# Sign masks written into an F32R view of the x ring, and the matmul operand taken from there

A Trainium2 kernel in raw Bass, reviewed for correctness before it was run.

## The reference

~~~python
import numpy as np
import jax
import jax.numpy as jnp
def _softmax(x, axis=-1):
    return jax.nn.softmax(x, axis=axis)
def _gelu(x):
    return jax.nn.gelu(x, approximate=True)
def _silu(x):
    return jax.nn.silu(x)
def _sigmoid(x):
    return jax.nn.sigmoid(x)
def _layernorm(x, axis=-1, eps=1e-05):
    m = jnp.mean(x, axis=axis, keepdims=True)
    v = jnp.var(x, axis=axis, keepdims=True)
    return (x - m) / jnp.sqrt(v + eps)
def _scatter_add(tgt, idx, src, axis=0):
    return tgt.at[idx].add(src)
def _segment_sum(src, seg, n):
    return jax.ops.segment_sum(src, seg, n)
kernel_name = 'mk_rec_standalone_d1_rec_r8_ec5f32'
def setup_inputs(seed: int=0):
    np.random.seed(seed)
    _w = jnp.asarray
    def _rec_inputs():
        import jax
        import jax.numpy as jnp
        _rk = jax.random.key(seed)
        r_x0 = jax.random.bernoulli(jax.random.fold_in(_rk, 1), 1e-05, (1024, 12500)).astype(jnp.float32)
        r_x1 = jax.random.bernoulli(jax.random.fold_in(_rk, 2), 2e-05, (1024, 6250)).astype(jnp.float32)
        r_x2 = jax.random.bernoulli(jax.random.fold_in(_rk, 3), 5e-05, (1024, 2500)).astype(jnp.float32)
        r_x3 = jax.random.bernoulli(jax.random.fold_in(_rk, 4), 0.0001, (1024, 1250)).astype(jnp.float32)
        r_x4 = jax.random.bernoulli(jax.random.fold_in(_rk, 5), 0.0002, (1024, 625)).astype(jnp.float32)
        r_x5 = jax.random.bernoulli(jax.random.fold_in(_rk, 6), 0.0005, (1024, 250)).astype(jnp.float32)
        r_x6 = jax.random.bernoulli(jax.random.fold_in(_rk, 7), 0.001, (1024, 1000)).astype(jnp.float32)
        r_x7 = jax.random.bernoulli(jax.random.fold_in(_rk, 8), 0.002, (1024, 500)).astype(jnp.float32)
        r_x8 = jax.random.bernoulli(jax.random.fold_in(_rk, 9), 0.005, (1024, 200)).astype(jnp.float32)
        r_x9 = jax.random.bernoulli(jax.random.fold_in(_rk, 10), 0.01, (1024, 100)).astype(jnp.float32)
        return (r_x0, r_x1, r_x2, r_x3, r_x4, r_x5, r_x6, r_x7, r_x8, r_x9)
    r_x0, r_x1, r_x2, r_x3, r_x4, r_x5, r_x6, r_x7, r_x8, r_x9 = _rec_inputs()
    def _L0_rec_setup():
        import jax, jax.numpy as jnp
        import numpy as np
        VOCABS = [12500, 6250, 2500, 1250, 625, 250, 1000, 500, 200, 100]
        BATCH = 1024
        EMB_DIM = 64
        key = jax.random.key(seed)
        inp = {}
        for i, v in enumerate(VOCABS):
            key, k_idx, k_w = jax.random.split(key, 3)
            idx = jax.random.randint(k_idx, (BATCH,), 0, v)
            inp[f'x{i}'] = jax.nn.one_hot(idx, v, dtype=jnp.float32)
            inp[f'w{i}'] = jax.random.normal(k_w, (v, EMB_DIM), dtype=jnp.float32) * 0.05
        return inp
    _L0_rec_all = _L0_rec_setup()
    _L0_rec_in = {k: v for k, v in _L0_rec_all.items() if k in ('w0', 'w1', 'w2', 'w3', 'w4', 'w5', 'w6', 'w7', 'w8', 'w9')}
    del _L0_rec_all
    return {'r_x0': r_x0, 'r_x1': r_x1, 'r_x2': r_x2, 'r_x3': r_x3, 'r_x4': r_x4, 'r_x5': r_x5, 'r_x6': r_x6, 'r_x7': r_x7, 'r_x8': r_x8, 'r_x9': r_x9, 'L0_rec_w0': _L0_rec_in['w0'], 'L0_rec_w1': _L0_rec_in['w1'], 'L0_rec_w2': _L0_rec_in['w2'], 'L0_rec_w3': _L0_rec_in['w3'], 'L0_rec_w4': _L0_rec_in['w4'], 'L0_rec_w5': _L0_rec_in['w5'], 'L0_rec_w6': _L0_rec_in['w6'], 'L0_rec_w7': _L0_rec_in['w7'], 'L0_rec_w8': _L0_rec_in['w8'], 'L0_rec_w9': _L0_rec_in['w9']}
def reference(r_x0, r_x1, r_x2, r_x3, r_x4, r_x5, r_x6, r_x7, r_x8, r_x9, L0_rec_w0, L0_rec_w1, L0_rec_w2, L0_rec_w3, L0_rec_w4, L0_rec_w5, L0_rec_w6, L0_rec_w7, L0_rec_w8, L0_rec_w9):
    import jax
    import jax.numpy as jnp
    def _L0_rec_ref(x0, x1, x2, x3, x4, x5, x6, x7, x8, x9, w0, w1, w2, w3, w4, w5, w6, w7, w8, w9):
        import jax, jax.numpy as jnp
        import numpy as np
        VOCABS = [12500, 6250, 2500, 1250, 625, 250, 1000, 500, 200, 100]
        BATCH = 1024
        EMB_DIM = 64
        xs = [x0, x1, x2, x3, x4, x5, x6, x7, x8, x9]
        ws = [w0, w1, w2, w3, w4, w5, w6, w7, w8, w9]
        embs = [jnp.dot(x, w) for x, w in zip(xs, ws)]
        emb_sum = embs[0]
        q_emb = jnp.dot(xs[0] ** 2, ws[0] ** 2)
        for i in range(1, len(xs)):
            emb_sum = emb_sum + embs[i]
            q_emb = q_emb + jnp.dot(xs[i] ** 2, ws[i] ** 2)
        fm_ans = 0.5 * (emb_sum ** 2 - q_emb)
        return jnp.concatenate([fm_ans] + embs, axis=-1)
    y = _L0_rec_ref(r_x0, r_x1, r_x2, r_x3, r_x4, r_x5, r_x6, r_x7, r_x8, r_x9, L0_rec_w0, L0_rec_w1, L0_rec_w2, L0_rec_w3, L0_rec_w4, L0_rec_w5, L0_rec_w6, L0_rec_w7, L0_rec_w8, L0_rec_w9)
    return y
_drawn_inputs = setup_inputs
def setup_inputs(seed=0):
    import zlib
    import numpy as np
    out = dict(_drawn_inputs(seed))
    spreads = {}
    factors = {}
    for name, (base, spread) in spreads.items():
        noise = np.random.default_rng([zlib.crc32(name.encode()), seed]).standard_normal(out[name].shape)
        drawn = base * np.exp(spread * noise) if base else spread * noise
        out[name] = jnp.asarray(drawn.astype(out[name].dtype))
    for name, factor in factors.items():
        out[name] = (out[name] * factor).astype(out[name].dtype)
    return out
~~~

## The kernel before

This version passed the check below.

~~~python
from contextlib import ExitStack
import concourse.bass as bass
from concourse import mybir
ALU = mybir.AluOpType
ACT = mybir.ActivationFunctionType
F32 = mybir.dt.float32
F32R = mybir.dt.float32r
U32 = mybir.dt.uint32
U8 = mybir.dt.uint8
BF16 = mybir.dt.bfloat16
I32 = mybir.dt.int32
P = 128
D = 64
BATCH = 1024
NB = BATCH // P
HALF = BATCH // 2
VOCABS = [12500, 6250, 2500, 1250, 625, 250, 1000, 500, 200, 100]
NT = len(VOCABS)
TILES = [-(-v // P) for v in VOCABS]
TAIL = [-(-(v - P * (tiles - 1)) // 16) * 16 if tiles > 1 else P for v, tiles in zip(VOCABS, TILES)]
H = "halves"
FULL = [2, 2, 2, 2]
ORDER = [
    (8, [[1, 1]]),
    (9, [[1]]),
    (5, [[1, 1]]),
    (4, [[2, 2, 1]]),
    (7, [[2, 1, 1]]),
    (3, [[2, 2, 2], [2, 1, 1]]),
    (1, [FULL] * 6 + [[1]]),
    (6, [[2, 2, 2, 1, 1]]),
    (0, [FULL] * 12 + [[1, 1]]),
    (2, [FULL, [2, 1, 1, 1, 1], [1, 1, 1, 1, H]]),
]
LAST = ORDER[-1][0]
CHUNK = max(FULL)
GROUP = sum(FULL)
LOAD = 4
RING = 20
LANDS = 16
SETS = 5
WHOLES = 3
PAIRS = 4
AHEAD = 3
COPY_AFTER, TURN_AFTER, TAKE_AFTER = 1, 2, 4
PROBE = 1.0 + 2.0 ** -20
class Chunk:
    def __init__(self, k, table, tile, n, at, half=None):
        self.k, self.table, self.tile, self.n, self.at = k, table, tile, n, at
        self.halves = (0, 1) if half is None else (half,)
        self.first, self.width = (half or 0) * HALF, len(self.halves) * HALF
        self.tail = tile + n == TILES[table]
        self.group = self.count = None
class Load:
    def __init__(self, i, table, tile, n, first, width, at):
        self.i, self.table, self.tile, self.n, self.at = i, table, tile, n, at
        self.first, self.width, self.length = first, width, n * width
        self.tail = tile + n == TILES[table]
        self.land, self.turn = i % LANDS, i // LANDS
class Count:
    def __init__(self, c, loads, chunks):
        self.c, self.loads, self.chunks = c, loads, chunks
        self.at, self.length = loads[0].at, sum(load.length for load in loads)
        for chunk in chunks:
            chunk.count = self
class Group:
    def __init__(self, g, place, table, tile, sizes, k):
        self.g, self.place, self.table, self.tile = g, place, table, tile
        self.whole, self.pair = g % WHOLES, g % PAIRS
        self.chunks, at = [], 0
        for n in sizes:
            if n == H:
                n = 2
                for half in range(2):
                    self.chunks.append(Chunk(k + len(self.chunks), table, tile + at, 1, at, half))
            else:
                self.chunks.append(Chunk(k + len(self.chunks), table, tile + at, n, at))
            at += n
        for chunk in self.chunks:
            chunk.group = self
        self.tiles, self.end = at, k + len(self.chunks)
        self.before = P - TAIL[table] if tile + at == TILES[table] > 1 else 0
        self.loads = 1 + (self.tiles > 1) + 1 if self.before else 1
def plan():
    groups, k = [], 0
    for n, (table, lists) in enumerate(ORDER):
        tile = 0
        for sizes in lists:
            groups.append(Group(len(groups), n, table, tile, sizes, k))
            k, tile = groups[-1].end, tile + groups[-1].tiles
        assert tile == TILES[table] and lists[-1][-1] == (H if table == LAST else 1)
    return groups
GROUPS = plan()
CHUNKS = [chunk for group in GROUPS for chunk in group.chunks]
NGROUPS, NCHUNKS = len(GROUPS), len(CHUNKS)
def plan_counts():
    lists = []
    for group in GROUPS:
        joined = []
        for chunk in group.chunks:
            most = 2 if group.table == LAST else LOAD
            if joined and (chunk.tail or sum(c.n for c in joined) + chunk.n > most or
                           len(chunk.halves) < len(joined[0].halves)):
                lists.append(joined)
                joined = []
            joined.append(chunk)
        lists.append(joined)
    loads, counts, at = [], [], 0
    for chunks in lists:
        one = chunks[0]
        if len(one.halves) == 1:
            parts = [(one.tile, 1), (one.tile + 1, 1)]
        elif one.table == LAST:
            parts = [(chunk.tile, chunk.n) for chunk in chunks]
        else:
            parts = [(one.tile, sum(chunk.n for chunk in chunks))]
        length = sum(n for _, n in parts) * BATCH
        at = 0 if at + length > RING * BATCH else at
        own = []
        for first in range(0, BATCH, one.width):
            for i, (tile, n) in enumerate(parts):
                here = at + first + sum(m for _, m in parts[:i]) * BATCH
                own.append(Load(len(loads) + len(own), one.table, tile, n, first, one.width, here))
        at += length
        counts.append(Count(len(counts), own, chunks))
        place = own[0].at
        for chunk in chunks:
            chunk.place, place = place, place + chunk.n * chunk.width
            chunk.load = max((load for load in own if load.at < place), key=lambda load: load.at)
        for load in own:
            load.count = counts[-1]
        loads += own
    counts[-1].loads.sort(key=lambda load: load.at)
    for load in loads:
        had = [other.count for other in loads[:load.i] if other.land == load.land or
               other.at < load.at + load.length and load.at < other.at + other.length]
        load.free = max([count.c + 1 for count in had] + [0])
    return loads, counts
LOADS, COUNTS = plan_counts()
FINAL = COUNTS.pop()
NCOUNTS = len(COUNTS)
BEGIN = [min(g.chunks[0].k for g in GROUPS if g.place == n) for n in range(NT)]
END = [max(g.end for g in GROUPS if g.place == n) for n in range(NT)]
W_LOADS = [sum(other.loads for other in GROUPS[:group.g + 1] if other.whole == group.whole)
           for group in GROUPS]
FLAG_MAX = P * sum(TILES) * BATCH
def due(k, after):
    return [n for n in range(NT - 1) if min(END[n] - 1 + after, NCHUNKS - 1) == k]
def rec_kernel(nc, xs, ws, out):
    x_dram = [x[0:P * (n - 1)].rearrange("(p t) b -> p (t b)", p=P) if n > 1 else None
              for n, x in zip(TILES, xs)]
    x_end = [x[max(P * (n - 2) + rows, 0):P * (n - 1) + rows] for n, rows, x in zip(TILES, TAIL, xs)]
    w_dram = [w.rearrange("(p t) d -> p (t d)", p=P) for w in ws]
    with ExitStack() as ctx:
        def sb(name, shape, dt):
            return ctx.enter_context(nc.sbuf_tensor(name, shape, dt))
        def sem(name):
            return ctx.enter_context(nc.semaphore(name))
        sums = ctx.enter_context(nc.psum_tensor("sums", [P, NB, 512], F32))
        x_ring = sb("x_ring", [P, RING * BATCH], F32)
        is_set = [sb(f"is_set{i}", [P, CHUNK * BATCH], F32R) for i in range(SETS)]
        is_one = [sb(f"is_one{i}", [P, LOAD * BATCH], U8) for i in range(2)]
        one_counts = sb("one_counts", [P, NCOUNTS], F32)
        set_counts = sb("set_counts", [P, NCHUNKS + 1], F32)
        one_sum = sb("one_sum", [P, 1], F32)
        set_sum = sb("set_sum", [P, 1], F32)
        odd_sum = sb("odd_sum", [P, 1], F32)
        inexact = sb("inexact", [P, 1], F32)
        minus_ones = sb("minus_ones", [P, 1], BF16)
        flag_sum = sb("flag_sum", [1, 1], F32)
        odd_flag = sb("odd_flag", [1, 1], I32)
        ones = sb("ones", [P, 1], F32)
        identity = sb("identity", [P, P], F32)
        probe = sb("probe", [P, 1], F32)
        probe_high = sb("probe_high", [P, 1], F32R)
        whole = [sb(f"whole{i}", [P, 2, GROUP, D], F32) for i in range(WHOLES)]
        high = [sb(f"high{i}", [P, GROUP, 2 * D], F32R) for i in range(PAIRS)]
        low = [sb(f"low{i}", [P, GROUP, 2 * D], F32R) for i in range(PAIRS)]
        turned = [sb(f"turned{i}", [P, BATCH], F32) for i in range(2)]
        total = sb("total", [P, BATCH], F32)
        weight = sb("weight", [P, 1], F32)
        results = sb("results", [P, NT + 1, NB, D], F32)
        w_landed = [sem(f"w_landed{i}") for i in range(WHOLES)]
        x_landed = [sem(f"x_landed{s}") for s in range(LANDS)]
        x_multiplied = sem("x_multiplied")
        ones_counted = sem("ones_counted")
        set_counted = sem("set_counted")
        squared = sem("squared")
        high_ready = sem("high_ready")
        probe_ready = sem("probe_ready")
        parts_ready = sem("parts_ready")
        constants = sem("constants")
        unit_ready = sem("unit_ready")
        sums_copied = sem("sums_copied")
        sums_turned = sem("sums_turned")
        emb_copied = sem("emb_copied")
        added = sem("added")
        total_turned = sem("total_turned")
        total_weighted = sem("total_weighted")
        squared_sum = sem("squared_sum")
        fm_ready = sem("fm_ready")
        sums_counted = sem("sums_counted")
        pieces_ready = sem("pieces_ready")
        half_multiplied = sem("half_multiplied")
        masked = sem("masked")
        flag_added = sem("flag_added")
        odd_summed = sem("odd_summed")
        flag_ready = sem("flag_ready")
        stored = sem("stored")
        gx_landed = sem("gx_landed")
        gw_landed = sem("gw_landed")
        gz_landed = sem("gz_landed")
        gx_ready = sem("gx_ready")
        g_multiplied = sem("g_multiplied")
        g_added = sem("g_added")
        g_chain = sem("g_chain")
        g_done = sem("g_done")
        block = ctx.enter_context(nc.Block())
        def in_ring(at, length):
            return x_ring[:, at:at + length]
        def upper(words):
            return words.bitcast(BF16).rearrange("p (e h) -> p e h", h=2)[:, :, 1]
        def part_of(group, part):
            return part[group.pair][:, 0:group.tiles, :].rearrange("p t (m d) -> p m t d", m=2)
        def summing(n, half):
            return 2 * (n % 2) + half
        def turning(n):
            return sums[:, 4 + n % 2, :].rearrange("p (b d) -> p b d", d=D)
        turned_total = sums[:, 6:8, :].rearrange("p a (b m d) -> p (a b) m d", m=2, d=D)
        last_ones = is_one[NCOUNTS % 2][:, :].bitcast(BF16)
        flag_terms = turned[(NT - 1) % 2][0:1, 0:HALF]
        pieces = results[:, 0, :, :].rearrange("p b d -> p (b d)")[:, 0:6 * D].rearrange(
            "p (i e) -> p i e", i=3)
        halves = (slice(0, NB // 2), slice(NB // 2, NB))
        half_squared = turned[NT % 2][:, 0:NB * D].rearrange("p (b d) -> p b d", d=D)
        g_total = in_ring(2 * BATCH, 2 * NB * D).rearrange("p (b m d) -> p b m d", m=2, d=D)
        g_weights = in_ring(4 * BATCH, 2 * D).rearrange("p (m d) -> p m d", m=2)
        @block.sync
        def _(sp):
            free = 0
            for load in LOADS:
                if load.free > free:
                    free = load.free
                    sp.wait_ge(ones_counted, free)
                    sp.wait_ge(set_counted, COUNTS[free - 1].chunks[-1].k + 1)
                at = load.tile * BATCH + load.first
                sp.dma_start(in_ring(load.at, load.length),
                             x_end[load.table][:, load.first:load.first + load.width] if load.tail else
                             x_dram[load.table][:, at:at + load.length]
                             ).then_inc(x_landed[load.land], 16)
            for n, (t, _) in enumerate(ORDER[:-1]):
                sp.wait_ge(emb_copied, n + 1)
                sp.dma_start(out[t + 1], results[:, t + 1, :, :]).then_inc(stored, 16)
            for half, blocks in enumerate(halves):
                sp.wait_ge(fm_ready, half + 1)
                sp.dma_start(out[0][:, blocks, :], results[:, 0, blocks, :]).then_inc(stored, 16)
            sp.wait_ge(flag_ready, 1)
            odd = sp.value_load(odd_flag[0:1, 0:1], min_val=0, max_val=FLAG_MAX)
            sp.wait_ge(stored, 16 * (NT + 2))
            with sp.If(odd != 0):
                base = zeros = 0
                for t in range(NT):
                    end, rows = TILES[t] - 1, TAIL[t]
                    if end:
                        with sp.Fori(0, end) as i:
                            sp.wait_ge(g_multiplied, base + i + 1)
                            sp.dma_start(in_ring(0, BATCH), x_dram[t][:, bass.ds(i * BATCH, BATCH)]
                                         ).then_inc(gx_landed, 16)
                            sp.dma_start(g_weights[:, 0, :], w_dram[t][:, bass.ds(i * D, D)]
                                         ).then_inc(gw_landed, 16)
                    sp.wait_ge(g_multiplied, base + end + 1)
                    sp.dma_start(in_ring(0, BATCH), x_end[t]).then_inc(gx_landed, 16)
                    w_end, before = w_dram[t][:, end * D:TILES[t] * D], P - rows if end else 0
                    if before:
                        sp.dma_start(g_weights[0:before, 0, :], w_end[rows:P]).then_inc(gz_landed, 16)
                        zeros += 1
                        sp.wait_ge(gz_landed, 16 * zeros)
                    sp.dma_start(g_weights[before:P, 0, :], w_end[0:P - before]).then_inc(gw_landed, 16)
                    base += TILES[t]
                sp.wait_ge(g_done, 1)
                for n in range(NT + 1):
                    sp.dma_start(out[n], results[:, n, :, :]).then_inc(stored, 16)
                sp.wait_ge(stored, 16 * (NT + 2) + 16 * (NT + 1))
        @block.scalar
        def _(act):
            def load_w(group):
                if group.g >= WHOLES:
                    act.wait_ge(parts_ready, group.g - WHOLES + 1)
                at, w, landed = group.tile * D, w_dram[group.table], w_landed[group.whole]
                straight = group.tiles - 1 if group.before else group.tiles
                if straight:
                    act.dma_start(whole[group.whole][:, 0, 0:straight, :], w[:, at:at + straight * D]
                                  ).then_inc(landed, 16)
                if group.before:
                    before, rows = group.before, P - group.before
                    end = whole[group.whole][:, 0, straight, :]
                    w_end = w[:, at + straight * D:at + group.tiles * D]
                    act.dma_start(end[before:P], w_end[0:rows]).then_inc(landed, 16)
                    act.dma_start(end[0:before], w_end[rows:P]).then_inc(landed, 16)
            def square(group):
                act.wait_ge(w_landed[group.whole], 16 * W_LOADS[group.g])
                w = whole[group.whole][:, :, 0:group.tiles, :]
                nc.scalar.activation(w[:, 1], w[:, 0], ACT.Square).then_inc(squared, 1)
            def count_set(chunk):
                act.wait_ge(x_landed[chunk.load.land], 16 * (chunk.load.turn + 1))
                if chunk.k >= SETS:
                    act.wait_ge(x_multiplied, chunk.k - SETS + 1)
                length = chunk.n * chunk.width
                nc.scalar.activation(
                    is_set[chunk.k % SETS][:, 0:length], in_ring(chunk.place, length).bitcast(U32),
                    ACT.Sign, accum_out=set_counts[:, chunk.k:chunk.k + 1]).then_inc(set_counted, 1)
            def copy_sums(n):
                act.wait_ge(x_multiplied, END[n])
                if n >= 2:
                    act.wait_ge(sums_turned, n - 1)
                    act.wait_ge(added, n - 1)
                at = summing(n, 0)
                nc.scalar.activation(turned[n % 2][:, :].rearrange("p (a b) -> p a b", a=2),
                                     sums[:, at:at + 2, :], ACT.Copy).then_inc(sums_copied, 1)
            def copy_emb(n, t):
                act.wait_ge(sums_turned, n + 1)
                nc.scalar.activation(results[:, t + 1, :, :], turning(n), ACT.Copy
                                     ).then_inc(emb_copied, 1)
            for group in GROUPS[:AHEAD]:
                load_w(group)
            act.wait_ge(constants, 8)
            for group in GROUPS[:AHEAD - 1]:
                square(group)
            for group in GROUPS:
                for c, chunk in enumerate(group.chunks):
                    count_set(chunk)
                    if c == min(1, len(group.chunks) - 1):
                        if group.g + AHEAD < NGROUPS:
                            load_w(GROUPS[group.g + AHEAD])
                    if c == min(2, len(group.chunks) - 1) and group.g + AHEAD - 1 < NGROUPS:
                        square(GROUPS[group.g + AHEAD - 1])
                    for n in due(chunk.k, COPY_AFTER):
                        copy_sums(n)
                    for n in due(chunk.k, TAKE_AFTER):
                        copy_emb(n, ORDER[n][0])
            for load in FINAL.loads[2:]:
                act.wait_ge(x_landed[load.land], 16 * (load.turn + 1))
            act.wait_ge(x_multiplied, NCHUNKS - SETS + 1)
            nc.scalar.activation(is_set[NCHUNKS % SETS][:, 0:BATCH],
                                 in_ring(FINAL.at + BATCH, BATCH).bitcast(U32), ACT.Sign,
                                 accum_out=set_counts[:, NCHUNKS:]).then_inc(set_counted, 1)
            n = NT - 1
            act.wait_ge(sums_turned, n)
            for half, blocks in enumerate(halves):
                act.wait_ge(added, n + half + 1)
                nc.scalar.activation(turned[n % 2][:, half * HALF:(half + 1) * HALF],
                                     sums[:, summing(n, half), :], ACT.Copy).then_inc(sums_copied, 1)
                act.wait_ge(total_turned, half + 1)
                nc.scalar.activation(half_squared[:, blocks, :], turned_total[:, blocks, 0, :], ACT.Square,
                                     scale=0.5).then_inc(squared_sum, 1)
            act.wait_ge(sums_turned, NT)
            nc.scalar.activation(results[:, LAST + 1, :, :], turning(n), ACT.Copy).then_inc(emb_copied, 1)
            act.wait_ge(emb_copied, NT)
            act.dma_start(out[LAST + 1], results[:, LAST + 1, :, :]).then_inc(stored, 16)
            act.wait_ge(odd_summed, 1)
            nc.scalar.activation(flag_terms, sums[0:1, summing(NT - 2, 0), :], ACT.Copy,
                                 accum_out=flag_sum[:, :]).then_inc(flag_added, 1)
            act.wait_ge(flag_added, 1)
            nc.scalar.activation(odd_flag[:, :], flag_sum[:, :], ACT.Copy).then_inc(flag_ready, 1)
        @block.gpsimd
        def _(pool):
            pool.wait_ge(constants, 8)
            nc.gpsimd.affine_select(identity[:, :], identity[:, :], [[-1, P]], ALU.is_equal, 0.0, base=0,
                                    channel_multiplier=1).then_inc(unit_ready, 1)
            nc.gpsimd.tensor_copy(probe_high[:, :], probe[:, :]).then_inc(probe_ready, 1)
            def weigh():
                pool.wait_ge(added, NT - 1)
                nc.gpsimd.tensor_scalar(total[:, :], total[:, :], weight[:, 0:1], None, ALU.mult
                                        ).then_inc(total_weighted, 1)
            adds_after = {}
            for n in range(NT - 1):
                ready = min(END[n] - 1 + COPY_AFTER, NCHUNKS - 1)
                at = min(CHUNKS[ready].group.g + AHEAD - 1, NGROUPS - 1)
                adds_after[at] = adds_after.get(at, []) + [n]
            for group in GROUPS:
                g = group.g
                w, first = whole[group.whole][:, :, 0:group.tiles, :], part_of(group, high)
                pool.wait_ge(squared, g + 1)
                if g >= PAIRS:
                    pool.wait_ge(x_multiplied, GROUPS[g - PAIRS].end)
                if g == NGROUPS - 1:
                    nc.gpsimd.tensor_copy(pieces[:, 0, :].rearrange("p (m d) -> p m d", m=2),
                                          whole[group.whole][:, :, group.tiles - 1, :]
                                          ).then_inc(pieces_ready, 1)
                nc.gpsimd.tensor_copy(first, w).then_inc(high_ready, 1)
                pool.wait_ge(high_ready, g + 1)
                nc.gpsimd.tensor_tensor(part_of(group, low), w, first.bitcast(F32),
                                        ALU.subtract).then_inc(parts_ready, 1)
                if g == NGROUPS - 1:
                    for i in range(2):
                        pool.wait_ge(pieces_ready, i + 1)
                        nc.gpsimd.tensor_tensor(pieces[:, i + 1, :], pieces[:, i, :], upper(pieces[:, i, :]),
                                                ALU.subtract).then_inc(pieces_ready, 1)
                for n in adds_after.get(g, []):
                    pool.wait_ge(sums_copied, n + 1)
                    if n:
                        pool.wait_ge(added, n)
                        nc.gpsimd.tensor_tensor(total[:, :], total[:, :], turned[n % 2][:, :], ALU.add
                                                ).then_inc(added, 1)
                    else:
                        nc.gpsimd.tensor_copy(total[:, :], turned[n % 2][:, :]).then_inc(added, 1)
            weigh()
            for half in range(2):
                for load in FINAL.loads[2 * half:2 * half + 2]:
                    pool.wait_ge(x_landed[load.land], 16 * (load.turn + 1))
                pool.wait_ge(ones_counted, NCOUNTS - 1)
                nc.gpsimd.tensor_scalar(last_ones[:, half * BATCH:(half + 1) * BATCH],
                                        in_ring(FINAL.at + half * BATCH, BATCH), 1.0, None, ALU.is_equal
                                        ).then_inc(masked, 1)
        @block.tensor
        def _(pe):
            def multiply(chunk):
                group, n = chunk.group, chunk.group.place
                pe.wait_ge(set_counted, chunk.k + 1)
                if chunk.k == BEGIN[n] and n >= 2:
                    pe.wait_ge(sums_copied, n - 1)
                x = is_set[chunk.k % SETS]
                for t in range(chunk.n):
                    for part in (low, high):
                        w = part[group.pair][:, chunk.at + t, :]
                        first = chunk.k == BEGIN[n] and t == 0 and part is low
                        for half in chunk.halves:
                            at = t * chunk.width + half * HALF - chunk.first
                            last = nc.tensor.matmul(sums[:, summing(n, half), :], w,
                                                    x[:, at:at + HALF], start=first, stop=False,
                                                    skip_group_check=True)
                last.then_inc(x_multiplied, 1)
            def multiply_last(half):
                load = FINAL.loads[2 + half]
                pe.wait_ge(x_landed[load.land], 16 * (load.turn + 1))
                pe.wait_ge(pieces_ready, 3)
                for i in range(3):
                    last = nc.tensor.matmul(sums[:, summing(NT - 1, half), :], upper(pieces[:, i, :]),
                                            upper(in_ring(load.at, HALF)), start=False, stop=False,
                                            skip_group_check=True)
                return last
            def turn(n, blocks):
                for b in range(blocks.start, blocks.stop):
                    last = nc.tensor.transpose(turning(n)[:, b, :], turned[n % 2][0:D, b * P:(b + 1) * P],
                                               identity[0:D, 0:D])
                return last
            pe.wait_ge(constants, 8)
            pe.wait_ge(unit_ready, 1)
            for group in GROUPS:
                pe.wait_ge(parts_ready, group.g + 1)
                for chunk in group.chunks:
                    if chunk.k == NCHUNKS - 1:
                        multiply_last(0).then_inc(half_multiplied, 1)
                        multiply_last(1)
                    multiply(chunk)
                    for n in due(chunk.k, TURN_AFTER):
                        pe.wait_ge(sums_copied, n + 1)
                        if n >= 2:
                            pe.wait_ge(emb_copied, n - 1)
                        turn(n, slice(0, NB)).then_inc(sums_turned, 1)
            n = NT - 1
            for half, blocks in enumerate(halves):
                pe.wait_ge(added, n + half + 1)
                for b in range(blocks.start, blocks.stop):
                    last = nc.tensor.transpose(turned_total[:, b, :, :], total[:, b * P:(b + 1) * P],
                                               identity[:, :])
                last.then_inc(total_turned, 1)
            pe.wait_ge(emb_copied, n - 1)
            for half, blocks in enumerate(halves):
                pe.wait_ge(sums_copied, n + half + 1)
                last = turn(n, blocks)
            last.then_inc(sums_turned, 1)
            flag = sums[0:1, summing(NT - 2, 0), :]
            for i in range(4):
                pe.wait_ge(masked, i // 2 + 1)
                nc.tensor.matmul(flag, minus_ones[:, :], last_ones[:, i * HALF:(i + 1) * HALF], start=i == 0,
                                 stop=False, skip_group_check=True)
            pe.wait_ge(sums_counted, 4)
            nc.tensor.matmul(flag[:, 0:1], inexact[:, :], ones[:, 0:1], start=False, stop=False,
                             skip_group_check=True)
            nc.tensor.matmul(flag[:, 0:1], odd_sum[:, :], ones[:, 0:1], start=False, stop=True,
                             skip_group_check=True).then_inc(odd_summed, 1)
            pe.wait_ge(flag_ready, 1)
            odd = pe.value_load(odd_flag[0:1, 0:1], min_val=0, max_val=FLAG_MAX)
            with pe.If(odd != 0):
                with pe.Fori(0, sum(TILES)) as i:
                    pe.wait_ge(gx_landed, 16 * (i + 1))
                    pe.wait_ge(gw_landed, 16 * (i + 1))
                    pe.wait_ge(gx_ready, 2 * (i + 1))
                    for b in range(NB):
                        block_b = slice(b * P, (b + 1) * P)
                        nc.tensor.matmul(sums[:, b, 0:D], in_ring(0, BATCH)[:, block_b],
                                         g_weights[:, 0, :], start=True, stop=True,
                                         skip_group_check=True)
                        last = nc.tensor.matmul(sums[:, b, D:2 * D], in_ring(BATCH, BATCH)[:, block_b],
                                                g_weights[:, 1, :], start=False, stop=True,
                                                skip_group_check=True)
                    last.then_inc(g_multiplied, 1)
        @block.vector
        def _(dve):
            nc.vector.memset(ones[:, :], 1.0).then_inc(constants, 1)
            nc.vector.memset(identity[:, :], 1.0).then_inc(constants, 1)
            nc.vector.memset(minus_ones[:, :], -1.0).then_inc(constants, 1)
            nc.vector.memset(probe[:, :], PROBE).then_inc(constants, 1)
            nc.vector.memset(weight[0:D, :], 1.0).then_inc(constants, 1)
            nc.vector.memset(weight[D:, :], 0.5).then_inc(constants, 1)
            nc.vector.memset(one_counts[:, :], 0.0).then_inc(constants, 1)
            nc.vector.memset(set_counts[:, :], 0.0).then_inc(constants, 1)
            dve.wait_ge(constants, 8)
            def count_ones(at, length, c):
                if c >= 2:
                    dve.wait_ge(ones_counted, c - 1)
                nc.vector.tensor_scalar(
                    is_one[c % 2][:, 0:length], in_ring(at, length), 1.0, None, ALU.is_equal, ALU.add,
                    accum_out=one_counts[:, c:c + 1]).then_inc(ones_counted, 1)
            dve.wait_ge(probe_ready, 1)
            nc.vector.tensor_scalar(inexact[:, :], probe_high[:, :].bitcast(F32), 1.0, None, ALU.not_equal
                                    ).then_inc(sums_counted, 1)
            for count in COUNTS:
                for load in count.loads:
                    dve.wait_ge(x_landed[load.land], 16 * (load.turn + 1))
                count_ones(count.at, count.length, count.c)
            n = NT - 1
            dve.wait_ge(total_weighted, 1)
            for half in range(2):
                if half == 0:
                    dve.wait_ge(half_multiplied, 1)
                else:
                    dve.wait_ge(x_multiplied, NCHUNKS)
                at = slice(half * HALF, (half + 1) * HALF)
                nc.vector.scalar_tensor_tensor(out=total[:, at], in0=sums[:, summing(n, half), :],
                                               scalar=weight[:, 0:1], in1=total[:, at], op0=ALU.mult,
                                               op1=ALU.add).then_inc(added, 1)
                if half == 0:
                    dve.wait_ge(ones_counted, NCOUNTS)
                    nc.vector.tensor_reduce(one_sum[:, :], one_counts[:, :], mybir.AxisListType.X, ALU.add
                                            ).then_inc(sums_counted, 1)
            dve.wait_ge(set_counted, NCHUNKS + 1)
            nc.vector.tensor_reduce(set_sum[:, :], set_counts[:, :], mybir.AxisListType.X, ALU.add
                                    ).then_inc(sums_counted, 1)
            dve.wait_ge(sums_counted, 3)
            nc.vector.tensor_tensor(odd_sum[:, :], set_sum[:, :], one_sum[:, :], ALU.subtract
                                    ).then_inc(sums_counted, 1)
            for half, blocks in enumerate(halves):
                dve.wait_ge(squared_sum, half + 1)
                nc.vector.scalar_tensor_tensor(out=results[:, 0, blocks, :], in0=half_squared[:, blocks, :],
                                               scalar=2.0, in1=turned_total[:, blocks, 1, :],
                                               op0=ALU.mult, op1=ALU.subtract).then_inc(fm_ready, 1)
            dve.wait_ge(flag_ready, 1)
            odd = dve.value_load(odd_flag[0:1, 0:1], min_val=0, max_val=FLAG_MAX)
            with dve.If(odd != 0):
                steps = [0]
                def g_link(ins):
                    ins.then_inc(g_chain, 1)
                    steps[0] += 1
                    dve.wait_ge(g_chain, steps[0])
                emb_sum, q_total, fm = g_total[:, :, 0, :], g_total[:, :, 1, :], results[:, 0, :, :]
                dve.wait_ge(stored, 16 * (NT + 2))
                nc.vector.nop().then_inc(g_multiplied, 1)
                g_link(nc.vector.memset(g_total[:, :, :, :], 0.0))
                base = 0
                for t in range(NT):
                    emb = results[:, t + 1, :, :]
                    g_link(nc.vector.memset(emb, 0.0))
                    def add_tile(i):
                        dve.wait_ge(gx_landed, 16 * (base + i + 1))
                        dve.wait_ge(gw_landed, 16 * (base + i + 1))
                        x, w = in_ring(0, BATCH), g_weights[:, 0, :]
                        nc.vector.tensor_tensor(in_ring(BATCH, BATCH), x, x, ALU.mult
                                                ).then_inc(gx_ready, 1)
                        nc.vector.tensor_tensor(g_weights[:, 1, :], w, w, ALU.mult).then_inc(gx_ready, 1)
                        dve.wait_ge(g_multiplied, base + i + 2)
                        nc.vector.tensor_tensor(emb, emb, sums[:, :, 0:D], ALU.add)
                        nc.vector.tensor_tensor(q_total, q_total, sums[:, :, D:2 * D], ALU.add
                                                ).then_inc(g_added, 1)
                        dve.wait_ge(g_added, base + i + 1)
                    if TILES[t] > 1:
                        with dve.Fori(0, TILES[t] - 1) as i:
                            add_tile(i)
                    add_tile(TILES[t] - 1)
                    base += TILES[t]
                    g_link(nc.vector.tensor_tensor(emb_sum, emb_sum, emb, ALU.add))
                g_link(nc.vector.tensor_tensor(fm, emb_sum, emb_sum, ALU.mult))
                g_link(nc.vector.tensor_tensor(fm, fm, q_total, ALU.subtract))
                nc.vector.tensor_scalar(fm, fm, 0.5, None, ALU.mult).then_inc(g_done, 1)
def kernel(**inputs):
    import numpy as _np
    import concourse.bacc as _bacc
    from concourse.bass_utils import run_bass_kernel_spmd as _run
    nc = _bacc.Bacc("TRN2", target_bir_lowering=False, num_devices=1)
    arrays, xs, ws = {}, [], []
    for i, (tiles, rows) in enumerate(zip(TILES, TAIL)):
        x, w = _np.asarray(inputs[f"r_x{i}"]), _np.asarray(inputs[f"L0_rec_w{i}"])
        full = P * (tiles - 1)
        x = _np.pad(x.T, ((0, full + rows - VOCABS[i]), (0, 0)))
        w = _np.pad(w, ((0, full + P - VOCABS[i]), (0, 0)))
        w = _np.concatenate([w[:full].reshape(P, tiles - 1, D), w[full:].reshape(P, 1, D)], 1)
        for name, a, aps in ((f"in_x{i}_dram", x, xs), (f"in_w{i}_dram", w.reshape(P * tiles, D), ws)):
            a = _np.ascontiguousarray(a)
            arrays[name] = a
            aps.append(nc.dram_tensor(name, a.shape, F32, kind="ExternalInput").ap())
    out = nc.dram_tensor("out_0_dram", (NT + 1, P, NB, D), F32, kind="ExternalOutput").ap()
    rec_kernel(nc, xs, ws, out)
    r = _run(nc, [arrays], core_ids=[0])
    got = r.results[0]["out_0_dram"]
    return _np.ascontiguousarray(got.transpose(2, 1, 0, 3).reshape(BATCH, (NT + 1) * D))
~~~

## The change

The change stops copying each chunk's 0/1 mask into a separate `is_set` buffer. It declares an F32R tensor `x_set` of the ring's size and closes it at once, so that `x_ring` is placed on the same bytes. ScalarE then turns each chunk into its Sign mask in place, and TensorE multiplies straight from the ring. This keeps the operand dtype float32r and removes the five-deep mask rotation from the main path.

~~~diff
--- before.py
+++ after.py
@@ -156,8 +156,10 @@
             return ctx.enter_context(nc.sbuf_tensor(name, shape, dt))
         def sem(name):
             return ctx.enter_context(nc.semaphore(name))
         sums = ctx.enter_context(nc.psum_tensor("sums", [P, NB, 512], F32))
+        with nc.sbuf_tensor("x_set", [P, RING * BATCH], F32R) as x_set:
+            pass
         x_ring = sb("x_ring", [P, RING * BATCH], F32)
         is_set = [sb(f"is_set{i}", [P, CHUNK * BATCH], F32R) for i in range(SETS)]
         is_one = [sb(f"is_one{i}", [P, LOAD * BATCH], U8) for i in range(2)]
         one_counts = sb("one_counts", [P, NCOUNTS], F32)
@@ -306,9 +308,9 @@
                 if chunk.k >= SETS:
                     act.wait_ge(x_multiplied, chunk.k - SETS + 1)
                 length = chunk.n * chunk.width
                 nc.scalar.activation(
-                    is_set[chunk.k % SETS][:, 0:length], in_ring(chunk.place, length).bitcast(U32),
+                    x_set[:, chunk.place:chunk.place+length], in_ring(chunk.place, length).bitcast(U32),
                     ACT.Sign, accum_out=set_counts[:, chunk.k:chunk.k + 1]).then_inc(set_counted, 1)
             def copy_sums(n):
                 act.wait_ge(x_multiplied, END[n])
                 if n >= 2:
@@ -426,9 +428,9 @@
                         first = chunk.k == BEGIN[n] and t == 0 and part is low
                         for half in chunk.halves:
                             at = t * chunk.width + half * HALF - chunk.first
                             last = nc.tensor.matmul(sums[:, summing(n, half), :], w,
-                                                    x[:, at:at + HALF], start=first, stop=False,
+                                                    x_set[:, chunk.place+at:chunk.place+at+HALF], start=first, stop=False,
                                                     skip_group_check=True)
                 last.then_inc(x_multiplied, 1)
             def multiply_last(half):
                 load = FINAL.loads[2 + half]
~~~

## The check

The check is the build for the chip, then a run in the instruction-level simulator with its race detector on. The run must end, and the outputs must be finite and agree with the reference within bounds. The ways it can end:

A. it passes
B. a data race: two accesses to the same memory (SBUF, PSUM or DRAM) that nothing orders, a PSUM bank conflict among them
C. a semaphore race: a wait that different increments can meet, or an increment or clear that is not ordered with a wait and can change what the wait sees
D. deadlock or hang: instructions wait on each other for ever, whether the build finds the cycle, the simulator stops, or the run times out
E. NaN or inf turns up in an output or on the way
F. wrong values: finite, but they differ from the reference by more than the check allows
G. a read of memory that was never written or still holds another tile's data, or an access out of bounds
H. the build refuses the kernel: no space, an operand or instruction that the hardware rules do not allow, or a check of the builder such as low-precision accumulation
I. the chip stops the program with an error

## The review, before the run

**Aliasing.** `with nc.sbuf_tensor("x_set", [P, RING * BATCH], F32R) as x_set: pass` releases 20·1024·4 = 81,920 bytes per partition. `x_ring`, allocated next with the same size, takes the same address. `x_set[:, a:b]` and `in_ring(a, b - a)` are then the same bytes, so there are two new accesses: ScalarE writes it, and every user of the ring must be ordered against that; TensorE reads it for the mask product, and every writer of the ring must be ordered against that.

**ScalarE write against VectorE read (least trusted).** `count_set` now writes `x_set[:, chunk.place:chunk.place+length]` after waiting on `x_landed` and, from chunk 5 on, on `x_multiplied`. `count_ones` reads `in_ring(at, length)` after waiting on `x_landed` and, from its third call, on its own `ones_counted`.
- Neither waits for the other. ScalarE never waits on `ones_counted`, and the count loop never waits on `set_counted`.
- For chunk 0, both are released by `x_landed[0] >= 16`, and both touch columns 0–1023. In the old code both were reads, so no order was needed.
- The check also loses meaning. If Sign runs first, VectorE counts the mask rather than the data, and a nonzero input other than 1.0 is missed.

**DMA refill against TensorE read.** SP reuses ring space after `sp.wait_ge(ones_counted, free)` and `sp.wait_ge(set_counted, COUNTS[free - 1].chunks[-1].k + 1)`. That was enough while the matmul read `is_set`.
- The first ten counts take ring tiles 0, 1, 2, 3, 4, 5–8, 9, 10–12, 13 and 14–17.
- The next count needs four tiles, wraps to 0–3, and gets `free = 4`. SP therefore waits for `ones_counted >= 4` and `set_counted >= 4`.
- TensorE's `multiply` of chunk 3 reads tile 3 after `set_counted >= 4`, the same event, plus `parts_ready`.
- Chunks below 5 have no `x_multiplied` wait in ScalarE's `count_set`, so even chunks 2 and 3 may be unmultiplied when the DMA overwrites them.
- Later, `x_multiplied >= k - 4` still leaves the newest four masks plus the current one unprotected. SP needs an `x_multiplied` wait and has none.

**Final chunk.** Pool's `last_ones` comparison reads `in_ring(FINAL.at + half * BATCH, BATCH)` after `x_landed` and `ones_counted`. ScalarE writes the two half chunks at `FINAL.at` in place. This is a further unordered read and write. `multiply_last` reads `FINAL.loads[2:]`, a tile that `count_set` does not write, so that read is safe.

**Semaphore counts.** No increment or wait changed. `set_counted` still reaches NCHUNKS + 1 and `x_multiplied` still reaches NCHUNKS. No new deadlock or ambiguous wait appears.

**Indices.** `chunk.place+at+HALF` follows the layout that `count_set` wrote: `at = t * chunk.width + half * HALF - chunk.first`. For half chunks `first` cancels, so the slice stays inside the chunk.

**Dtype.** The matmul operand is still a float32r tensor written by an activation. The input is still read through `bitcast(U32)`, one element to one element at the same address, so the in-place instruction itself is sound.

**Numerics.** With 0/1 inputs Sign returns the same 0.0 or 1.0, so a favourable interleaving gives correct values. An early refill would feed another tile's x into the product.

**Space and initial contents.** `x_set` adds no live bytes. Each slice that TensorE reads was first landed by DMA and written by ScalarE. Using a handle after its context closes could be refused by the builder, but the address is already fixed, so this is a small risk.

**PSUM.** Banks and accumulation flags are unchanged. `is_set` still serves the last activation, and the leftover `x = is_set[...]` is harmless.

The race detector should report an overlap on the ring at the first chunks, before any comparison of values.

Chances: A 4%, B 84%, C 1%, D 1%, E 1%, F 4%, G 2%, H 3%, I 0%.
Forecast: B

## The result

The version failed with a data race.

~~~text
RaceCondition: Single-core race (core 0)
WRITE(x_set) without proper synchronization with prior op READ(x_ring) which is DVE instruction #10, but this WRITE is only synchronized with DVE instructions through #8.
Prior Instruction I-2341 : DVE TensorScalarPtr wait:S[x_landed0]>=16 out=[dt.uint8@is_one0_set:[[4096, 128], [1, 1024]], dt.float32@one_counts_set:[[64, 128], [1, 1]]] in=[dt.float32@x_ring_set:[[20480, 128], [1, 1024]], 1] op0=AluOpType.is_equal reverse0=False op1=AluOpType.add reverse1=False apply_transpose=False is_tensor_scalar_addr=False is_scalar_tensor_tensor=False is_tensor_tensor_scan=False negate_second_output=False  update:S[ones_counted]++1
Current Instruction I-484 : ACT Activation wait:S[x_landed0]>=16 out=[dt.float32r@x_set_set:[[20480, 128], [1, 1024]], dt.float32@set_counts_set:[[113, 128], [1, 1]]] in=[dt.uint32@x_ring_set:[[20480, 128], [1, 1024]], 0, 1, 0] func=ActivationFunctionType.Sign  update:S[set_counted]++1
~~~

## The repair

A later version passed the same check. Against the failing version:

~~~diff
--- before.py
+++ after.py
@@ -157,12 +157,10 @@
         def sem(name):
             return ctx.enter_context(nc.semaphore(name))
         sums = ctx.enter_context(nc.psum_tensor("sums", [P, NB, 512], F32))
-        with nc.sbuf_tensor("x_set", [P, RING * BATCH], F32R) as x_set:
-            pass
         x_ring = sb("x_ring", [P, RING * BATCH], F32)
         is_set = [sb(f"is_set{i}", [P, CHUNK * BATCH], F32R) for i in range(SETS)]
         is_one = [sb(f"is_one{i}", [P, LOAD * BATCH], U8) for i in range(2)]
-        one_counts = sb("one_counts", [P, NCOUNTS], F32)
+        one_counts = sb("one_counts", [P, NCOUNTS + 1], F32)
         set_counts = sb("set_counts", [P, NCHUNKS + 1], F32)
         one_sum = sb("one_sum", [P, 1], F32)
         set_sum = sb("set_sum", [P, 1], F32)
@@ -309,7 +307,7 @@
                     act.wait_ge(x_multiplied, chunk.k - SETS + 1)
                 length = chunk.n * chunk.width
                 nc.scalar.activation(
-                    x_set[:, chunk.place:chunk.place+length], in_ring(chunk.place, length).bitcast(U32),
+                    is_set[chunk.k % SETS][:, 0:length], in_ring(chunk.place, length).bitcast(U32),
                     ACT.Sign, accum_out=set_counts[:, chunk.k:chunk.k + 1]).then_inc(set_counted, 1)
             def copy_sums(n):
                 act.wait_ge(x_multiplied, END[n])
@@ -407,13 +405,11 @@
                     else:
                         nc.gpsimd.tensor_copy(total[:, :], turned[n % 2][:, :]).then_inc(added, 1)
             weigh()
-            for half in range(2):
-                for load in FINAL.loads[2 * half:2 * half + 2]:
-                    pool.wait_ge(x_landed[load.land], 16 * (load.turn + 1))
-                pool.wait_ge(ones_counted, NCOUNTS - 1)
-                nc.gpsimd.tensor_scalar(last_ones[:, half * BATCH:(half + 1) * BATCH],
-                                        in_ring(FINAL.at + half * BATCH, BATCH), 1.0, None, ALU.is_equal
-                                        ).then_inc(masked, 1)
+            for load in FINAL.loads[:2]:
+                pool.wait_ge(x_landed[load.land], 16 * (load.turn + 1))
+            pool.wait_ge(ones_counted, NCOUNTS - 1)
+            nc.gpsimd.tensor_scalar(last_ones[:, 0:BATCH], in_ring(FINAL.at, BATCH), 1.0, None, ALU.is_equal
+                                    ).then_inc(masked, 1)
         @block.tensor
         def _(pe):
             def multiply(chunk):
@@ -429,7 +425,7 @@
                         for half in chunk.halves:
                             at = t * chunk.width + half * HALF - chunk.first
                             last = nc.tensor.matmul(sums[:, summing(n, half), :], w,
-                                                    x_set[:, chunk.place+at:chunk.place+at+HALF], start=first, stop=False,
+                                                    x[:, at:at + HALF], start=first, stop=False,
                                                     skip_group_check=True)
                 last.then_inc(x_multiplied, 1)
             def multiply_last(half):
@@ -461,20 +457,19 @@
                             pe.wait_ge(emb_copied, n - 1)
                         turn(n, slice(0, NB)).then_inc(sums_turned, 1)
             n = NT - 1
+            pe.wait_ge(emb_copied, n - 1)
             for half, blocks in enumerate(halves):
                 pe.wait_ge(added, n + half + 1)
                 for b in range(blocks.start, blocks.stop):
                     last = nc.tensor.transpose(turned_total[:, b, :, :], total[:, b * P:(b + 1) * P],
                                                identity[:, :])
                 last.then_inc(total_turned, 1)
-            pe.wait_ge(emb_copied, n - 1)
-            for half, blocks in enumerate(halves):
                 pe.wait_ge(sums_copied, n + half + 1)
                 last = turn(n, blocks)
             last.then_inc(sums_turned, 1)
             flag = sums[0:1, summing(NT - 2, 0), :]
-            for i in range(4):
-                pe.wait_ge(masked, i // 2 + 1)
+            pe.wait_ge(masked, 1)
+            for i in range(2):
                 nc.tensor.matmul(flag, minus_ones[:, :], last_ones[:, i * HALF:(i + 1) * HALF], start=i == 0,
                                  stop=False, skip_group_check=True)
             pe.wait_ge(sums_counted, 4)
@@ -509,11 +504,11 @@
             nc.vector.memset(one_counts[:, :], 0.0).then_inc(constants, 1)
             nc.vector.memset(set_counts[:, :], 0.0).then_inc(constants, 1)
             dve.wait_ge(constants, 8)
-            def count_ones(at, length, c):
+            def count_ones(at, length, c, to=0):
                 if c >= 2:
                     dve.wait_ge(ones_counted, c - 1)
                 nc.vector.tensor_scalar(
-                    is_one[c % 2][:, 0:length], in_ring(at, length), 1.0, None, ALU.is_equal, ALU.add,
+                    is_one[c % 2][:, to:to + length], in_ring(at, length), 1.0, None, ALU.is_equal, ALU.add,
                     accum_out=one_counts[:, c:c + 1]).then_inc(ones_counted, 1)
             dve.wait_ge(probe_ready, 1)
             nc.vector.tensor_scalar(inexact[:, :], probe_high[:, :].bitcast(F32), 1.0, None, ALU.not_equal
@@ -522,6 +517,9 @@
                 for load in count.loads:
                     dve.wait_ge(x_landed[load.land], 16 * (load.turn + 1))
                 count_ones(count.at, count.length, count.c)
+            for load in FINAL.loads[2:]:
+                dve.wait_ge(x_landed[load.land], 16 * (load.turn + 1))
+            count_ones(FINAL.at + BATCH, BATCH, NCOUNTS, 2 * BATCH)
             n = NT - 1
             dve.wait_ge(total_weighted, 1)
             for half in range(2):
@@ -534,7 +532,7 @@
                                                scalar=weight[:, 0:1], in1=total[:, at], op0=ALU.mult,
                                                op1=ALU.add).then_inc(added, 1)
                 if half == 0:
-                    dve.wait_ge(ones_counted, NCOUNTS)
+                    dve.wait_ge(ones_counted, NCOUNTS + 1)
                     nc.vector.tensor_reduce(one_sum[:, :], one_counts[:, :], mybir.AxisListType.X, ALU.add
                                             ).then_inc(sums_counted, 1)
             dve.wait_ge(set_counted, NCHUNKS + 1)
~~~

## Which parts matter

Each of these was run through the same check:

- the repair without its part at lines 525 to 537 (from `n = NT - 1`) of the failing version: passed the check
- only the part of the repair at lines 312 to 416 (from `x_set[:, chunk.place:chunk.place+length], in_ring(chunk.place, length)`) of the failing version: read memory that it had not written, or went out of bounds ("RuntimeError: Attempt to read data for sbuf tensor x_set (id: 6) accessed memory that's potentially conflicting with /   - x_ring (line 156, ")
- only the part of the repair at lines 432 to 464 (from `x_set[:, chunk.place+at:chunk.place+at+HALF], start=first, stop=False,`) of the failing version: read memory that it had not written, or went out of bounds ("RuntimeError: Attempt to read data for sbuf tensor is_set0 (id: 8) accessed memory that's uninitialized")
- the repair without its part at lines 160 to 165 (from `with nc.sbuf_tensor("x_set", [P, RING * BATCH], F32R) as x_set:`) of the failing version: was refused by the build ("IndexError: slice (Some(64), Some(65), None) for dimension 1 is out of range [0, 64] for [128, 64] /   line 605, in kernel: rec_kernel(nc, xs, ws, out) /   line 498, in rec_kernel: @block.vector")
- the repair without its part at lines 470 to 477 (from `pe.wait_ge(emb_copied, n - 1)`) of the failing version: deadlocked ("DeadlockException: Deadlock detected! / simulate(): machine quiescent with 20 timeline(s) still parked — deadlock: /   core 0 I-1005: parked on DeviceAcquire { device: Engine { engine: Activation, component: WAIT_STAGE }, role: OTHER, parts: DeviceParts { mask: 65535, mode: 0 } }")
- only the part of the repair at lines 470 to 477 (from `pe.wait_ge(emb_copied, n - 1)`) of the failing version: failed with a data race, as before

## Why

**The fault.** The allocation `with nc.sbuf_tensor("x_set", [P, RING * BATCH], F32R) as x_set:` closes at once, and `x_ring`, of the same size, is allocated next on the same bytes. Two messages show the overlap. The race report sets a write of `x_set` against a read of `x_ring`, and one partial run says `x_set` is "potentially conflicting with" `x_ring`.

Before the change, ScalarE's Sign and VectorE's count both only read the ring, so nothing had to order them. After it, the Sign output is `x_set[:, chunk.place:chunk.place+length]`, a write over the bytes that `count_ones` reads through `in_ring(at, length)`. No wait was added.

**The message, counted out.** VectorE issues eight memsets (#1 to #8), then the `inexact` comparison (#9), then the first `count_ones` (#10). Chunk 0 is one tile of table 8, at ring column 0 with length 1024, loaded by load 0. Load 0 uses `x_landed[0]` at turn 0, so the threshold is 16. Load 16, the next on that semaphore, needs 32.

Both reported instructions wait for `x_landed0>=16` and span 1024 columns, so they belong to chunk 0. ScalarE's only earlier link to VectorE is `act.wait_ge(constants, 8)`, which covers the eight memsets: "only synchronized with DVE instructions through #8". Count #10 is therefore unordered with the Sign write.

**What removes it.** Two lines of the repair do: the activation writes `is_set[chunk.k % SETS][:, 0:length]` again, and the matmul reads `x[:, at:at + HALF]` again. ScalarE then only reads the ring, so this is a cure and not a silenced check. The kernel before the change has exactly these lines and passed. Undoing the change is thus a sufficient repair, and it has been run.

The two lines belong together. With the part holding the ScalarE line but not the matmul line (312 to 416, which also holds Pool's change), the matmul read `x_set`, which nothing had written under that name. With the part holding the matmul line but not the ScalarE line (432 to 464), it read `is_set0` uninitialised. Each run stopped on that read, so neither shows whether the race was still pending. In the second the racing write is still in the code.

**What has nothing to do with it.** Apart from dropping the `x_set` declaration, the rest changes the final count and the tail order on TensorE.
- The part at 470 to 477 alone left the race as before. The repair without it deadlocked. There TensorE's flag loop waits for `masked` at 2 when `i` is 2, while Pool, the only source, now increments `masked` once. ScalarE's later wait on `odd_summed` depends on that loop. Which wait the parked Activation instruction I-1005 is, the message does not say.
- The repair without 525 to 537 passed, so VectorE's added final count is not needed to pass.
- The repair without 160 to 165 was refused. The slice of `one_counts` at `[64, 65]` is out of range because its widening was left out. That run says nothing about the leftover `x_set` declaration.

**Not settled.** The run stopped at the first race. Three other points were never reached: SP's refill against TensorE's read of a mask, Pool's read of `FINAL.at` against the in-place Sign, and the values. A ScalarE wait on `ones_counted` before each Sign could order the Sign writes after VectorE's counts, but would not order SP's refill against TensorE or Pool's read against the Sign (not run).

## On a chip

The architecture page of the Trainium skill says engines run in parallel and that unsynchronised access to the same memory is a real hazard, so the missing order exists on a chip too. By the code, the reported pair does no harm to 0/1 inputs, since Sign leaves them unchanged. If Sign ran first on an input such as 2.0, VectorE would count the resulting 1.0, the flag could stay zero and the exact path would be skipped; none of this was run on a chip.

## The review in hindsight

The review was right, and the deciding step was "Neither waits for the other", worked out for chunk 0 from `x_landed[0] >= 16` and columns 0–1023. That is the reported pair.

One step in its second hazard is wrong: "The next count needs four tiles, wraps to 0–3, and gets `free = 4`." Table 3's first group is `[2, 2, 2]`. `plan_counts` joins 2 + 2 into tiles 14–17 and then flushes the remaining 2 at the end of the group. That count needs two tiles and fits exactly at 18–19, because `at + length > RING * BATCH` is false at equality. The first wrap comes one count later: table 3's `[2, 1, 1]` joins 2 + 1 into three tiles at 0–2, and `free` is 3.

The conclusion there still follows from the code. SP waits for `set_counted` at 3, the same event that releases chunk 2's matmul, and for no `x_multiplied`. Running `LOADS` through by hand with the per-group flush would have given the right numbers. The forecast does not rest on them.

## What to carry to other kernels

When a change makes an operation write in place over a buffer that several engines read, list every reader of those bytes under every tensor name and find the wait that orders each one against the new write. Readers that shared a load semaphore needed no order among themselves; once one of them writes, that semaphore orders nothing between them. When a consumer moves from a private copy to a shared ring, check that the ring's refill waits for that consumer as well.
